# A change to a kernel

A Trainium2 kernel in Tile for eight cores. Each change is traced through the code before it is run; then its result is given, and at the end why.

## The inputs

From the reference program:

~~~python
kernel_name = 'mk_adaln_d1_jaxref_r8_900f2b'
~~~

The reference program's inputs, by name, type and shape, before any split over the cores:

~~~text
L0_attn_x: bfloat16 [8, 512, 128]
L0_attn_W_in: bfloat16 [384, 128]
L0_attn_W_zxbcdt: bfloat16 [772, 128]
L0_attn_conv_w: bfloat16 [512, 4]
L0_attn_conv_b: bfloat16 [512]
L0_attn_dt_bias: bfloat16 [4]
L0_attn_A_log: bfloat16 [4]
L0_attn_D_param: bfloat16 [4]
L0_attn_norm_pre_w: bfloat16 [128]
L0_attn_norm_gated_w: bfloat16 [256]
L0_attn_W_out: bfloat16 [128, 256]
L0_ffn_w_router: bfloat16 [128, 8]
L0_ffn_w1: bfloat16 [8, 128, 512]
L0_ffn_b1: bfloat16 [8, 512]
L0_ffn_w2: bfloat16 [8, 512, 128]
L0_ffn_b2: bfloat16 [8, 128]
L0_c: bfloat16 [8, 128]
L0_wmod: bfloat16 [128, 768]
~~~

## The kernel

This version passes the check below.

~~~python
import numpy as np
import ml_dtypes
import concourse.bass as bass
from concourse import mybir
from concourse.replica_groups import get_cc_xor_peer_info
F32 = mybir.dt.float32
BF16 = mybir.dt.bfloat16
ACT = mybir.ActivationFunctionType
ALU = mybir.AluOpType
AX = mybir.AxisListType
ET = mybir.EngineType
P = 128
T = 512
NT = 4
H = 4
NE = 8
EPS = 1e-5
LN_EXP = "natural_log_exp_and_others"
def input_shard_spec():
    core = ("core_a", "core_b", "hbm")
    return {"L0_attn_x": (core, None, None), "L0_c": (core, None)}
def _constants():
    ident = np.eye(P, dtype=np.float32)
    rot = np.zeros((P, P), np.float32)
    for o in range(P):
        rot[o ^ 4, o] = 1.0
    upper = np.triu(np.ones((P, P), np.float32))
    lower = np.tril(np.ones((P, P), np.float32), -1)
    mask = -32768.0 * lower
    consts = np.concatenate([ident, rot, upper, -upper, lower, mask], axis=1)
    inv = 1.0 / 10000.0 ** (np.arange(0, 8, 2, dtype=np.float32) / 8)
    freqs = np.arange(T, dtype=np.float32)[None, :] * inv[:, None]
    d = np.arange(P)
    cos = np.cos(freqs)[d % 4]
    sin = np.sin(freqs)[d % 4] * np.where((d % 8) < 4, -1.0, 1.0)[:, None]
    rope = np.concatenate([cos, sin], axis=1)
    return consts.astype(ml_dtypes.bfloat16), rope.astype(ml_dtypes.bfloat16)
def bc(ap, shape):
    return ap.to_broadcast(shape)
def kernel(tc, ins, outs):
    nc = tc.nc
    out = outs[0]
    consts_np, rope_np = _constants()
    consts_d = nc.inline_tensor(consts_np)
    rope_d = nc.inline_tensor(rope_np)
    V, S, G, PE, SP = nc.vector, nc.scalar, nc.gpsimd, nc.tensor, nc.sync
    A = lambda name: ins[name][:]
    with (
        tc.sbuf_pool(name="sb", bufs=1) as sb,
        tc.sbuf_pool(name="work", bufs=3) as wk,
        tc.psum_pool(name="ps", bufs=5) as ps,
        tc.psum_pool(name="pso", bufs=3) as pso,
        tc.manual_schedule(engines={ET.Activation, ET.DVE, ET.PE, ET.Pool, ET.SP}),
    ):
        def bank(dtype=F32, width=512, parts=P):
            return ps.tile([parts, width], dtype, tag="bank", name="bank")
        def obank(dtype=F32, width=512, parts=P):
            return pso.tile([parts, width], dtype, tag="obank", name="obank")
        def sbt(shape, dtype, name):
            return sb.tile(shape, dtype, name=name)
        x_sb = sbt([P, NT, P], BF16, "x_sb")
        cst = sbt([P, 6 * P], BF16, "cst")
        c_sb = sbt([P, 1], BF16, "c_sb")
        wmod = sbt([P, 6, P], BF16, "wmod")
        wq = sbt([P, P], BF16, "wq")
        rope = sbt([P, 2, T], BF16, "rope")
        wzx = sbt([P, 6, P], BF16, "wzx")
        wdt = sbt([H, P], BF16, "wdt")
        cw4 = sbt([4, T], BF16, "cw4")
        rows = sbt([6, P], BF16, "rows")
        npw = sbt([1, P], BF16, "npw")
        row1 = sbt([1, 12], BF16, "row1")
        wout = sbt([P, 2, P], BF16, "wout")
        w1 = sbt([P, NE, 512], BF16, "w1")
        w2 = sbt([P, NE, 4, P], BF16, "w2")
        b1 = sbt([NE, 512], BF16, "b1")
        b2 = sbt([NE, P], BF16, "b2")
        wr = sbt([P, NE], BF16, "wr")
        S.dma_start(out=cst[:], in_=consts_d[:])
        with nc.allow_non_contiguous_dma(reason="one column"):
            S.dma_start(out=c_sb[:], in_=A("L0_c").rearrange("o d -> d o"))
        SP.dma_start(out=x_sb[:].rearrange("p (a k) d -> p a k d", a=2), in_=A("L0_attn_x")[0].rearrange("(a p k) d -> p a k d", a=2, k=2))
        SP.dma_start(out=wmod[:], in_=A("L0_wmod").rearrange("k (m d) -> k m d", m=6))
        G.dma_start(out=wq[:], in_=A("L0_attn_W_in")[0:P, :])
        G.dma_start(out=cw4[:], in_=A("L0_attn_conv_w").rearrange("(j p) k -> j (p k)", j=4))
        SP.dma_start(out=npw[:], in_=A("L0_attn_norm_pre_w").unsqueeze(0))
        SP.dma_start(out=wzx[:], in_=A("L0_attn_W_zxbcdt")[0:768, :].rearrange("(j p) d -> p j d", p=P))
        SP.dma_start(out=wdt[:], in_=A("L0_attn_W_zxbcdt")[768:772, :])
        SP.dma_start(out=rope[:], in_=rope_d[:].rearrange("p (a t) -> p a t", a=2))
        G.dma_start(out=row1[:, 0:4], in_=A("L0_attn_dt_bias").unsqueeze(0))
        G.dma_start(out=row1[:, 4:8], in_=A("L0_attn_A_log").unsqueeze(0))
        G.dma_start(out=row1[:, 8:12], in_=A("L0_attn_D_param").unsqueeze(0))
        SP.dma_start(out=rows[0:2, :], in_=A("L0_attn_norm_gated_w").rearrange("(j p) -> j p", p=P))
        SP.dma_start(out=rows[2:6, :], in_=A("L0_attn_conv_b").rearrange("(j p) -> j p", p=P))
        SP.dma_start(out=wout[:], in_=A("L0_attn_W_out").rearrange("o (j f) -> o j f", j=2))
        SP.dma_start(out=wr[:], in_=A("L0_ffn_w_router"))
        SP.dma_start(out=b1[:], in_=A("L0_ffn_b1"))
        SP.dma_start(out=b2[:], in_=A("L0_ffn_b2"))
        for g in range(2):
            sl = slice(4 * g, 4 * g + 4)
            SP.dma_start(out=w2[:, sl], in_=A("L0_ffn_w2")[sl].rearrange("e (p c) d -> p e c d", p=P))
            SP.dma_start(out=w1[:, sl], in_=A("L0_ffn_w1")[sl].rearrange("e d h -> d e h"))
        ident, rot = cst[:, 0:P], cst[:, P:2 * P]
        upper, nupper, lower = cst[:, 2 * P:3 * P], cst[:, 3 * P:4 * P], cst[:, 4 * P:5 * P]
        mask = cst[:, 5 * P:6 * P]
        S.preload_act_table_set(LN_EXP)
        ones = sbt([P, P], BF16, "ones")
        V.memset(ones[:], 1.0)
        eps_t = sbt([P, 1], F32, "eps_t")
        V.memset(eps_t[:], EPS)
        one_t = sbt([P, 1], F32, "one_t")
        V.memset(one_t[:], 1.0)
        hp = sbt([P, 4 + T], BF16, "hp")
        G.memset(hp[:, 0:4], 0.0)
        eio = sbt([P, NE], F32, "eio")
        G.iota(eio[:], [[1, NE]], base=0, channel_multiplier=0, allow_small_or_imprecise_dtypes=True)
        def warm(n):
            w_ps = bank()
            for _ in range(n):
                PE.matmul(w_ps[:], ones[:], bc(ones[:, 0:1], [P, T]), start=True, stop=True)
        warm(6)
        st1 = sbt([P, NT, 6], F32, "st1")
        mv1 = sbt([P, NT, 2], F32, "mv1")
        sg = sbt([P, 1], F32, "sg")
        sc = sbt([P, 1], BF16, "sc")
        S.activation(sg[:], c_sb[:], ACT.Exp, scale=-1.0)
        V.bn_stats(st1[:, 0, :], x_sb[:, 0, :])
        V.bn_stats(st1[:, 1, :], x_sb[:, 1, :])
        V.bn_stats(st1[:, 2, :], x_sb[:, 2, :])
        V.tensor_scalar_add(sg[:], sg[:], 1.0)
        V.bn_stats(st1[:, 3, :], x_sb[:, 3, :])
        V.reciprocal(sg[:], sg[:])
        for t in range(NT):
            V.bn_aggr(mv1[:, t, :], st1[:, t, :])
        V.tensor_mul(sc[:], sg[:], c_sb[:])
        rs1 = sbt([P, NT, 1], F32, "rs1")
        S.activation(rs1[:], mv1[:, :, 1:2], ACT.Ln, bias=eps_t[:])
        S.activation(rs1[:], rs1[:], ACT.Exp, scale=-0.5)
        mod_ps = obank()
        for m in range(6):
            PE.matmul(mod_ps[:, m:m + 1], wmod[:, m, :], sc[:], start=True, stop=True)
        PE.matmul(mod_ps[:, P:2 * P], bc(sc[:], [P, P]), wmod[:, 5, :], start=True, stop=True)
        wqT_ps = bank()
        PE.matmul(wqT_ps[:, 0:2 * P], wq[:], cst[:, 0:2 * P], start=True, stop=True)
        cw_ps = obank()
        for k in range(4):
            PE.matmul(cw_ps[:, 4 * k:4 * k + 4], cw4[:, k::4], ident[0:4, 0:4], start=True, stop=True)
        wqT = sbt([P, 2, P], BF16, "wqT")
        S.activation(wqT[:].rearrange("p a d -> p (a d)"), wqT_ps[:, 0:2 * P], ACT.Copy)
        convf = sbt([P, 4, 4], F32, "convf")
        dtap = sbt([P, 4, 4, P], BF16, "dtap")
        wcT = sbt([P, 4, 4, P], BF16, "wcT")
        xn = sbt([P, NT, P], BF16, "xn")
        mod = sbt([P, 6], F32, "mod")
        scale1 = sbt([P, 2], F32, "scale1")
        hT = sbt([P, T], BF16, "hT")
        hT4 = hT[:].rearrange("d (a p k) -> d a k p", a=2, k=2)
        xnTs = [bank(BF16), bank(BF16)]
        for t in range(NT):
            V.tensor_scalar(xn[:, t, :], x_sb[:, t, :], mv1[:, t, 0:1], rs1[:, t, :], op0=ALU.subtract, op1=ALU.mult)
            PE.transpose(xnTs[t // 2][:, (t % 2) * P:(t % 2 + 1) * P], xn[:, t, :], ident)
            if t == 0:
                V.tensor_copy(mod[:], mod_ps[:, 0:6])
                V.tensor_copy(convf[:].rearrange("p k j -> p (k j)"), cw_ps[:, 0:16])
            if t == 1:
                V.tensor_scalar_add(scale1[:], mod[:, 1:5:3], 1.0)
        S.activation(hT4[:, 0], xnTs[0][:, 0:2 * P].rearrange("d (k p) -> d k p", k=2), ACT.Identity, scale=scale1[:, 0:1], bias=mod[:, 0:1])
        V.tensor_scalar(hT4[:, 1], xnTs[1][:, 0:2 * P].rearrange("d (k p) -> d k p", k=2), scale1[:, 0:1], mod[:, 0:1], op0=ALU.mult, op1=ALU.add)
        for j in (2, 3, 0, 1):
            G.tensor_tensor(dtap[:, j], bc(ident.unsqueeze(1), [P, 4, P]), bc(convf[:, :, j].unsqueeze(2), [P, 4, P]), op=ALU.mult)
        npw_ps = bank()
        PE.matmul(npw_ps[:, 0:1], npw[:], ones[0:1, 0:1], start=True, stop=True)
        npf = sbt([P, 1], F32, "npf")
        S.activation(npf[:], npw_ps[:, 0:1], ACT.Copy)
        wzT_ps = bank()
        for j in range(2):
            PE.matmul(wzT_ps[:, j * P:(j + 1) * P], wzx[:, j, :], ident, start=True, stop=True)
        PE.matmul(wzT_ps[:, 2 * P:2 * P + H], wdt[:], ident[0:H, 0:H], start=True, stop=True)
        wzT = sbt([P, 2 * P + H], BF16, "wzT")
        S.activation(wzT[:], wzT_ps[:, 0:2 * P + H], ACT.Copy, scale=npf[:])
        q2_ps = bank()
        PE.matmul(q2_ps[:], wqT[:, 1, :], hT[:], start=True, stop=True)
        q_ps = bank()
        PE.matmul(q_ps[:], wqT[:, 0, :], hT[:], start=True, stop=True)
        def tap_weights(j, on_act):
            pst = bank()
            PE.matmul(pst[:], wzx[:, 2 + j, :], dtap[:, j].rearrange("p k d -> p (k d)"), start=True, stop=True)
            dst = wcT[:, j].rearrange("p k d -> p (k d)")
            if on_act:
                S.activation(dst, pst[:], ACT.Copy, scale=npf[:])
            else:
                V.tensor_scalar_mul(dst, pst[:], npf[:])
        qq = sbt([P, T], BF16, "qq")
        S.activation(qq[:], q2_ps[:], ACT.Square)
        ra = sbt([P, T], BF16, "ra")
        rb = sbt([P, T], BF16, "rb")
        qT = sbt([P, T], BF16, "qT")
        V.tensor_mul(ra[:], q_ps[:], rope[:, 0, :])
        V.tensor_mul(rb[:], q2_ps[:], rope[:, 1, :])
        dt_ps = obank()
        rt = sbt([P, NT], F32, "rt")
        rtb = sbt([P, NT], BF16, "rtb")
        warm(1)
        for t in range(NT):
            PE.matmul(dt_ps[:, 16 + t:17 + t], qq[:, t * P:(t + 1) * P], ones[:, 0:1], start=True, stop=True)
        S.activation(rt[:], dt_ps[:, 16:20], ACT.Ln, bias=eps_t[:], scale=1.0 / P)
        S.activation(rtb[:], rt[:], ACT.Exp, scale=-0.5)
        tap_weights(2, True)
        prm_ps = obank()
        PE.matmul(prm_ps[:, 0:6], rows[:], ident[0:6, 0:6], start=True, stop=True)
        PE.matmul(prm_ps[:, 6:14], ones[0:1, :], row1[:, 0:8], start=True, stop=True)
        for q in range(2):
            PE.matmul(prm_ps[64 * q:64 * q + 64, 14:16], ones[0:1, 0:64], row1[:, 8 + q:12:2], start=True, stop=True)
        prf = sbt([P, 16], F32, "prf")
        S.activation(prf[:], prm_ps[:, 0:16], ACT.Copy)
        negA = sbt([P, H], F32, "negA")
        S.activation(negA[:], prf[:, 10:14], ACT.Exp)
        rq_ps = bank()
        for t in range(NT):
            PE.matmul(rq_ps[:, t * P:(t + 1) * P], bc(rtb[:, t:t + 1], [P, P]), ident, start=True, stop=True)
        for t in range(NT):
            for i, r in enumerate((ra, rb)):
                PE.matmul(dt_ps[:, t * H:(t + 1) * H], r[:, t * P:(t + 1) * P], wzT[:, 2 * P:2 * P + H], start=(i == 0), stop=(i == 1))
        tap_weights(3, True)
        warm(3)
        V.tensor_add(qT[:], ra[:], rb[:])
        dtr = sbt([P, NT, H], F32, "dtr")
        V.tensor_tensor(dtr[:], dt_ps[:, 0:16].rearrange("p (t h) -> p t h", h=H), bc(rtb[:].unsqueeze(2), [P, NT, H]), op=ALU.mult)
        V.tensor_tensor(dtr[:], dtr[:], bc(prf[:, 6:10].unsqueeze(1), [P, NT, H]), op=ALU.add)
        nab = sbt([P, NT, H], F32, "nab")
        V.scalar_tensor_tensor(nab[:], dtr[:], -1.0, dtr[:], op0=ALU.mult, op1=ALU.min)
        u = sbt([P, NT, H], F32, "u")
        S.activation(u[:], nab[:], ACT.Exp)
        l1p = sbt([P, NT, H], F32, "l1p")
        S.activation(l1p[:], u[:], ACT.Ln, bias=one_t[:])
        S.preload_act_table_set("silu_and_others")
        V.tensor_mul(hp[:, 4:], qT[:], rq_ps[:])
        tap_weights(0, False)
        tap_weights(1, False)
        lo_b = sbt([P, NT, H], F32, "lo_b")
        V.scalar_tensor_tensor(lo_b[:], u[:], -0.5, u[:], op0=ALU.mult, op1=ALU.mult)
        V.tensor_add(lo_b[:], lo_b[:], u[:])
        V.tensor_tensor(l1p[:], l1p[:], lo_b[:], op=ALU.max)
        V.tensor_tensor(l1p[:], l1p[:], u[:], op=ALU.min)
        dt = sbt([P, NT, H], F32, "dt")
        V.scalar_tensor_tensor(dt[:], dtr[:], 0.0, l1p[:], op0=ALU.max, op1=ALU.add)
        adt = sbt([P, NT, H], F32, "adt")
        V.scalar_tensor_tensor(adt[:], dt[:], -1.0, bc(negA[:].unsqueeze(1), [P, NT, H]), op0=ALU.mult, op1=ALU.mult)
        ah = sbt([P, NT, H], BF16, "ah")
        V.tensor_scalar_max(ah[:], adt[:], -120.0)
        gbr = sbt([P, P], F32, "gbr")
        S.activation(gbr[:], mod_ps[:, P:2 * P], ACT.Copy)
        def floored(dst, src, shape, name):
            sign = sbt(shape, F32, name + "_sign")
            pos = sbt(shape, F32, name + "_pos")
            neg = sbt(shape, F32, name + "_neg")
            G.tensor_scalar(sign[:], src, 0.0, None, op0=ALU.is_ge)
            G.tensor_scalar_max(pos[:], src, 0.25)
            G.tensor_scalar_min(neg[:], src, -0.25)
            G.tensor_tensor(pos[:], pos[:], neg[:], op=ALU.subtract)
            G.tensor_tensor(pos[:], pos[:], sign[:], op=ALU.mult)
            G.tensor_tensor(dst, pos[:], neg[:], op=ALU.add)
        gate = sbt([P, 1], F32, "gate")
        gbb = sbt([P, P], BF16, "gbb")
        dga = sbt([P, P], BF16, "dga")
        dD = sbt([P, 2, P], BF16, "dD")
        floored(gate[:], mod[:, 2:3], [P, 1], "ga")
        G.tensor_scalar_mul(dga[:], ident, gate[:])
        for j in range(2):
            G.tensor_scalar_mul(dD[:, j, :], ident, prf[:, 14 + j:15 + j])
        floored(gbb[:], gbr[:], [P, P], "gb")
        xbc = sbt([P, 4, T], BF16, "xbc")
        gz = sbt([P, 2, T], BF16, "gz")
        gd = sbt([P, NT, P], BF16, "gd")
        go = sbt([P, 6, P], BF16, "go")
        BT, CT = xbc[:, 2, :], xbc[:, 3, :]
        off0 = (0, 3, 5)
        def conv(j):
            cps = bank()
            for k in range(4):
                PE.matmul(cps[:], wcT[:, j, k, :], hp[:, 1 + k:1 + k + T], start=(k == 0), stop=(k == 3))
            S.activation(xbc[:, j, :], cps[:], ACT.Silu, bias=prf[:, 2 + j:3 + j])
        def zproj(j):
            zps = bank()
            PE.matmul(zps[:], wzT[:, j * P:(j + 1) * P], hp[:, 4:], start=True, stop=True)
            S.activation(gz[:, j, :], zps[:], ACT.Silu)
        def cb(c):
            g_ps = bank()
            PE.matmul(g_ps[:, 0:T - c * P], BT[:, c * P:(c + 1) * P], CT[:, c * P:], start=True, stop=True)
            V.tensor_copy(gd[:, c, :], g_ps[:, 0:P])
            if c < 3:
                V.tensor_copy(go[:, off0[c]:off0[c] + 3 - c, :], g_ps[:, P:T - c * P].rearrange("p (a l) -> p a l", l=P))
        for j in (2, 3, 0, 1):
            conv(j)
        woT_ps = bank()
        for j in range(2):
            PE.matmul(woT_ps[:, j * P:(j + 1) * P], wout[:, j, :], dga[:], start=True, stop=True)
        woT = sbt([P, 2, P], BF16, "woT")
        for j in range(2):
            V.tensor_scalar_mul(woT[:, j, :], woT_ps[:, j * P:(j + 1) * P], prf[:, j:j + 1])
        def tile_cols(t):
            a, k = divmod(t, 2)
            return slice(256 * a + k, 256 * a + 256, 2)
        xr_ps = bank()
        for t in range(NT):
            PE.matmul(xr_ps[:, t * P:(t + 1) * P], qT[:, tile_cols(t)], dga[:], start=True, stop=True)
        xr = sbt([P, NT, P], F32, "xr")
        V.tensor_add(xr[:].rearrange("p t d -> p (t d)"), xr_ps[:], x_sb[:].rearrange("p t d -> p (t d)"))
        zproj(0)
        cb(0)
        cb(1)
        zproj(1)
        cb(2)
        cb(3)
        S.preload_act_table_set(LN_EXP)
        pr_ps = obank()
        first = True
        def pair(dst, w, c0, n):
            nonlocal first
            PE.matmul(pr_ps[:, dst * H:(dst + n) * H], w, ah[:, c0:c0 + n, :].rearrange("p c h -> p (c h)"), start=first, stop=False, skip_group_check=True)
            first = False
        pair(0, lower, 0, 3)
        pair(3, lower, 0, 2)
        pair(3, ones[:], 1, 2)
        pair(5, lower, 0, 1)
        pair(5, ones[:], 1, 1)
        pair(5, ones[:], 2, 1)
        slot = {(0, 1): 0, (1, 2): 1, (2, 3): 2, (0, 2): 3, (1, 3): 4, (0, 3): 5}
        wp = sbt([P, 6, H], F32, "wp")
        S.activation(wp[:].rearrange("p a h -> p (a h)"), pr_ps[:, 0:24], ACT.Exp)
        E = sbt([P, NT, H, P], BF16, "E")
        M = sbt([P, NT, H, P], BF16, "M")
        def decay(c):
            d_ps = bank()
            d3 = d_ps[:].rearrange("p (h l) -> p h l", h=H)
            PE.matmul(d3, ident, bc(mask.unsqueeze(1), [P, H, P]), start=True, stop=False, skip_group_check=True)
            PE.matmul(d3, nupper, bc(ah[:, c, :].unsqueeze(2), [P, H, P]), start=False, stop=False, skip_group_check=True)
            for h in range(H):
                PE.matmul(d3[:, h, :], bc(ah[:, c, h:h + 1], [P, P]), upper, start=False, stop=(h == H - 1), skip_group_check=True)
            S.activation(E[:, c].rearrange("p h l -> p (h l)"), d_ps[:], ACT.Exp)
        def mask_cb(c):
            V.tensor_tensor(M[:, c], E[:, c], bc(gd[:, c, :].unsqueeze(1), [P, H, P]), op=ALU.mult)
        dl = [sbt([P, 2, P], BF16, "dl0"), sbt([P, 2, 2 * P], BF16, "dl1")]
        zs = ((1,), (2, 3))
        def decay_in(a):
            dl_ps = obank()
            n = len(zs[a])
            for j in range(2):
                for i, z in enumerate(zs[a]):
                    for q in range(2):
                        PE.matmul(dl_ps[64 * q:64 * q + 64, (j * n + i) * P:(j * n + i + 1) * P], bc(ah[:, z, 2 * j + q:2 * j + q + 1], [P, 64]), upper, start=True, stop=True)
            S.activation(dl[a][:].rearrange("p j l -> p (j l)"), dl_ps[:, 0:2 * n * P], ACT.Exp)
        xt = sbt([P, NT, H, 64], BF16, "xt")
        xd = sbt([P, NT, H, 64], BF16, "xd")
        xw = sbt([P, 6, H, 64], BF16, "xw")
        def transposed(a):
            xt_ps = pso.tile([P, 2, 2, P], BF16, tag="obank", name="xt_ps")
            for j in range(2):
                for k in range(2):
                    PE.transpose(xt_ps[:, k, j, :], xbc[:, j, (2 * a + k) * P:(2 * a + k + 1) * P], ident)
            V.tensor_copy(xt[:, 2 * a:2 * a + 2].rearrange("p c h e -> p (c h e)"), xt_ps[:].rearrange("p c j e -> p (c j e)"))
            G.tensor_tensor(xd[:, 2 * a:2 * a + 2].rearrange("p c h e -> p (c h) e"), xt[:, 2 * a:2 * a + 2].rearrange("p c h e -> p (c h) e"), bc(dt[:, 2 * a:2 * a + 2].rearrange("p c h -> p (c h)").unsqueeze(2), [P, 2 * H, 64]), op=ALU.mult)
        def scaled(eng, a, c, n):
            eng.tensor_tensor(xw[:, a:a + n].rearrange("p c h e -> p (c h) e"), xt[:, c:c + n].rearrange("p c h e -> p (c h) e"), bc(wp[:, a:a + n].rearrange("p c h -> p (c h)").unsqueeze(2), [P, n * H, 64]), op=ALU.mult)
        transposed(0)
        transposed(1)
        V.tensor_mul(wp[:, 0:3], wp[:, 0:3], dt[:, 0:3])
        V.tensor_mul(wp[:, 3:5], wp[:, 3:5], dt[:, 0:2])
        V.tensor_mul(wp[:, 5:6], wp[:, 5:6], dt[:, 0:1])
        scaled(V, 0, 0, 1)
        scaled(G, 3, 0, 2)
        scaled(G, 5, 0, 1)
        scaled(G, 1, 1, 2)
        decay(0)
        decay(1)
        decay_in(0)
        mask_cb(0)
        mask_cb(1)
        decay(2)
        decay(3)
        decay_in(1)
        w2g = sbt([P, NE, 4, P], BF16, "w2g")
        b2g = sbt([NE, P], BF16, "b2g")
        for e in range(NE):
            G.tensor_tensor(w2g[:, e], w2[:, e], bc(gbb[:].unsqueeze(1), [P, 4, P]), op=ALU.mult)
            if e == 1:
                G.tensor_mul(b2g[:], b2[:], gbb[0:NE, :])
        yg = [sbt([P, 2, 256], BF16, "yg%d" % a) for a in range(2)]
        ysq = [sbt([P, 2, 256], BF16, "ysq%d" % a) for a in range(2)]
        yo = [sbt([P, 2, len(zs[a]) * P], BF16, "yo%d" % a) for a in range(2)]
        y_bank = [None, None]
        def y_skip(a):
            y_ps = bank()
            y_bank[a] = y_ps[:].rearrange("p (j l) -> p j l", j=2)
            for j in range(2):
                PE.matmul(y_bank[a][:, j, :], dD[:, j, :], xbc[:, j, 256 * a:256 * a + 256], start=(j == 0), stop=False, skip_group_check=True)
        def y_off(a):
            o_ps = obank()
            n = len(zs[a])
            for j in range(2):
                for i, z in enumerate(zs[a]):
                    for c in range(z):
                        PE.matmul(o_ps[:, (j * n + i) * P:(j * n + i + 1) * P], xw[:, slot[(c, z)], 2 * j:2 * j + 2, :].rearrange("p h e -> p (h e)"), go[:, off0[c] + z - c - 1, :], start=(c == 0), stop=(c == z - 1))
            V.tensor_mul(yo[a][:].rearrange("p j l -> p (j l)"), o_ps[:, 0:2 * n * P], dl[a][:].rearrange("p j l -> p (j l)"))
        def y_diag(a):
            for j in range(2):
                for c in (2 * a, 2 * a + 1):
                    for q in range(2):
                        h = 2 * j + q
                        PE.matmul(y_bank[a][64 * q:64 * q + 64, j, (c - 2 * a) * P:(c - 2 * a + 1) * P], xd[:, c, h, :], M[:, c, h, :], start=False, stop=False, skip_group_check=True)
        def y_sum(a):
            PE.matmul(y_bank[a][:, :, 256 - len(zs[a]) * P:], ident, yo[a][:], start=False, stop=True, skip_group_check=True)
        def y_gate(a):
            V.tensor_mul(yg[a][:], y_bank[a], gz[:, :, 256 * a:256 * a + 256])
        a_bank, s_bank = [None, None], [None, None]
        def out_proj(a):
            a_bank[a] = bank()
            for k in range(2):
                for j in range(2):
                    PE.matmul(a_bank[a][:, k * P:(k + 1) * P], yg[a][:, j, k::2], woT[:, j, :], start=(j == 0), stop=(j == 1))
        def y_norm(a):
            s_bank[a] = obank()
            for k in range(2):
                for j in range(2):
                    PE.matmul(s_bank[a][:, k:k + 1], ysq[a][:, j, k::2], ones[:, 0:1], start=(j == 0), stop=(j == 1))
        rg = sbt([P, NT], F32, "rg")
        x1 = sbt([P, NT, P], F32, "x1")
        st2 = sbt([P, NT, 6], F32, "st2")
        mv2 = sbt([P, NT, 2], F32, "mv2")
        rs2 = sbt([P, NT], F32, "rs2")
        xn2 = sbt([P, NT, P], BF16, "xn2")
        h2T = [sbt([P, 256], BF16, "h2T%d" % a) for a in range(2)]
        mhalf = sbt([P, 2], F32, "mhalf")
        G.memset(mhalf[:], -0.5)
        def x1_half(a):
            for k in range(2):
                t = 2 * a + k
                V.scalar_tensor_tensor(x1[:, t, :], a_bank[a][:, k * P:(k + 1) * P], rg[:, t:t + 1], xr[:, t, :], op0=ALU.mult, op1=ALU.add)
        def stats(a):
            for t in (2 * a, 2 * a + 1):
                V.bn_stats(st2[:, t, :], x1[:, t, :])
            for t in (2 * a, 2 * a + 1):
                V.bn_aggr(mv2[:, t, :], st2[:, t, :])
        def normed(a):
            xnT2 = bank(BF16)
            for k in range(2):
                t = 2 * a + k
                V.tensor_scalar(xn2[:, t, :], x1[:, t, :], mv2[:, t, 0:1], rs2[:, t:t + 1], op0=ALU.subtract, op1=ALU.mult)
                PE.transpose(xnT2[:, k * P:(k + 1) * P], xn2[:, t, :], ident)
            return xnT2
        def h2_half(a, xnT2):
            V.tensor_scalar(h2T[a][:], xnT2[:, 0:256], scale1[:, 1:2], mod[:, 3:4], op0=ALU.mult, op1=ALU.add)
        y_skip(0)
        y_off(0)
        y_diag(0)
        y_sum(0)
        y_gate(0)
        S.activation(ysq[0][:], yg[0][:], ACT.Square)
        y_skip(1)
        y_off(1)
        mask_cb(2)
        mask_cb(3)
        out_proj(0)
        y_diag(1)
        y_norm(0)
        S.activation(rg[:, 0:2], s_bank[0][:, 0:2], ACT.Ln, bias=eps_t[:], scale=1.0 / 256)
        S.activation(rg[:, 0:2], rg[:, 0:2], ACT.Exp, scale=-0.5)
        y_sum(1)
        x1_half(0)
        stats(0)
        S.activation(rs2[:, 0:2], mv2[:, 0:2, 1], ACT.Ln, bias=eps_t[:])
        S.activation(rs2[:, 0:2], rs2[:, 0:2], ACT.Exp, scale=-0.5)
        S.preload_act_table(ACT.Gelu_apprx_tanh)
        y_gate(1)
        out_proj(1)
        warm(4)
        xnT2 = normed(0)
        V.tensor_mul(ysq[1][:], yg[1][:], yg[1][:])
        h2_half(0, xnT2)
        y_norm(1)
        b1_ps = pso.tile([P, 4, NE], F32, tag="obank", name="b1_ps")
        for c in range(4):
            PE.matmul(b1_ps[:, c, :], b1[:, c::4], ident[0:NE, 0:NE], start=True, stop=True)
        b1f = sbt([P, 4, NE], F32, "b1f")
        V.tensor_copy(b1f[:], b1_ps[:])
        V.tensor_scalar(rg[:, 2:4], s_bank[1][:, 0:2], 1.0 / 256, EPS, op0=ALU.mult, op1=ALU.add)
        G.tensor_tensor(rg[:, 2:4], rg[:, 2:4], mhalf[:], op=ALU.pow)
        lg = sbt([P, NT, NE], F32, "lg")
        top = sbt([P, NT, 8], F32, "top")
        tix = sbt([P, NT, 8], mybir.dt.uint32, "tix")
        ex = sbt([P, NT, NE], F32, "ex")
        exd = sbt([P, NT, NE], F32, "exd")
        th = sbt([P, NT, NE], F32, "th")
        den = sbt([P, NT, 1], F32, "den")
        tif = sbt([P, NT, 2], F32, "tif")
        sel = sbt([P, NT, NE], F32, "sel")
        sel2 = sbt([P, NT, NE], F32, "sel2")
        wgt = sbt([P, NT, NE], F32, "wgt")
        wgb = sbt([P, NT, NE], BF16, "wgb")
        wT = [sbt([NE, 256], BF16, "wT%d" % a) for a in range(2)]
        acc = sbt([P, NT, P], F32, "acc")
        def router_a(a):
            s2 = slice(2 * a, 2 * a + 2)
            lg_ps = obank()
            for k in range(2):
                PE.matmul(lg_ps[:, k * NE:(k + 1) * NE], h2T[a][:, k * P:(k + 1) * P], wr[:], start=True, stop=True)
            V.tensor_copy(lg[:, s2].rearrange("p t e -> p (t e)"), lg_ps[:, 0:2 * NE])
            for t in (2 * a, 2 * a + 1):
                V.max(top[:, t, :], lg[:, t, :])
            for t in (2 * a, 2 * a + 1):
                V.max_index(tix[:, t, :], top[:, t, :], lg[:, t, :])
            V.tensor_tensor(ex[:, s2], lg[:, s2], bc(top[:, s2, 0:1], [P, 2, NE]), op=ALU.subtract)
            V.tensor_copy(tif[:, s2], tix[:, s2, 0:2])
            S.activation(th[:, s2].rearrange("p t e -> p (t e)"), ex[:, s2].rearrange("p t e -> p (t e)"), ACT.Tanh, scale=0.5)
        def router_b(a):
            s2 = slice(2 * a, 2 * a + 2)
            eio3 = bc(eio[:].unsqueeze(1), [P, 2, NE])
            V.tensor_scalar(exd[:, s2], th[:, s2], -1.0, 1.0, op0=ALU.mult, op1=ALU.add)
            V.tensor_tensor(sel[:, s2], eio3, bc(tif[:, s2, 0:1], [P, 2, NE]), op=ALU.is_equal)
            V.reciprocal(exd[:, s2], exd[:, s2])
            V.tensor_tensor(sel2[:, s2], eio3, bc(tif[:, s2, 1:2], [P, 2, NE]), op=ALU.is_equal)
            V.scalar_tensor_tensor(ex[:, s2], th[:, s2], 1.0, exd[:, s2], op0=ALU.add, op1=ALU.mult)
            V.tensor_add(sel[:, s2], sel[:, s2], sel2[:, s2])
            V.reduce_sum(den[:, s2], ex[:, s2], axis=AX.X)
            V.tensor_mul(sel[:, s2], sel[:, s2], ex[:, s2])
            V.reciprocal(den[:, s2], den[:, s2])
            V.tensor_tensor(wgt[:, s2], sel[:, s2], bc(den[:, s2], [P, 2, NE]), op=ALU.mult)
            V.tensor_copy(wgb[:, s2], wgt[:, s2])
        def router_c1(a):
            wT_ps = pso.tile([NE, 256], BF16, tag="obank", name="wT_ps")
            for k in range(2):
                PE.transpose(wT_ps[:, k * P:(k + 1) * P], wgb[:, 2 * a + k, :], ident)
            V.tensor_copy(wT[a][:], wT_ps[:])
        def router_c2(a):
            bb_ps = obank()
            for k in range(2):
                PE.matmul(bb_ps[:, k * P:(k + 1) * P], wT[a][:, k * P:(k + 1) * P], b2g[:], start=True, stop=True)
            V.tensor_add(acc[:, 2 * a:2 * a + 2].rearrange("p t d -> p (t d)"), bb_ps[:, 0:256], x1[:, 2 * a:2 * a + 2].rearrange("p t d -> p (t d)"))
        mine = [sbt([P, 2, P], BF16, "mine%d" % a) for a in range(2)]
        EARLY = 2
        steps = [(0, e, c) for e in range(EARLY) for c in range(4)]
        steps += [(2, e, c) for e in range(EARLY, NE) for c in range(4)]
        steps += [(1, e, c) for e in range(EARLY) for c in range(4)]
        hts = {}
        o_cur = None
        def up(part, e, c):
            h_ps = bank()
            ht = wk.tile([P, T], BF16, tag="ht%d" % c, name="ht")
            n = 512 if part == 2 else 256
            for a in ((0, 1) if part == 2 else (part,)):
                o = 256 * a if part == 2 else 0
                PE.matmul(h_ps[:, o:o + 256], w1[:, e, c::4], h2T[a][:], start=True, stop=True)
            S.activation(ht[:, 0:n], h_ps[:, 0:n], ACT.Gelu_apprx_tanh, bias=b1f[:, c, e:e + 1])
            hts[(part, e, c)] = ht
        def down(part, e, c):
            nonlocal o_cur
            if c == 0:
                o_cur = obank()
            ht = hts.pop((part, e, c))
            tiles = range(4) if part == 2 else range(2)
            for t in tiles:
                PE.matmul(o_cur[:, t * P:(t + 1) * P], ht[:, t * P:(t + 1) * P], w2g[:, e, c, :], start=(c == 0 and t == 0), stop=(c == 3), skip_group_check=True)
            if c == 3:
                for i in tiles:
                    t = i + 2 * (part == 1)
                    last = (e == NE - 1 and t < 2) or (part == 1 and e == EARLY - 1)
                    dst = mine[t // 2][:, t % 2, :] if last else acc[:, t, :]
                    V.scalar_tensor_tensor(dst, o_cur[:, i * P:(i + 1) * P], wgt[:, t, e:e + 1], acc[:, t, :], op0=ALU.mult, op1=ALU.add)
        pend = 0
        def downs(n):
            nonlocal pend
            for _ in range(n):
                down(*steps[pend])
                pend += 1
        for i, step in enumerate(steps):
            if i == 8:
                h2_half(1, xnT2)
            up(*step)
            if i == 1:
                router_a(0)
                x1_half(1)
                stats(1)
                V.tensor_scalar_add(rs2[:, 2:4], mv2[:, 2:4, 1], EPS)
                G.tensor_tensor(rs2[:, 2:4], rs2[:, 2:4], mhalf[:], op=ALU.pow)
                router_b(0)
            if i == 6:
                router_c1(0)
                xnT2 = normed(1)
                router_c2(0)
            if i == 9:
                router_a(1)
                router_b(1)
            if i == 12:
                router_c1(1)
            if i == 13:
                router_c2(1)
            if i >= 7:
                downs(1)
                if i % 4 == 0 and i - pend > 3:
                    downs(1)
        downs(len(steps) - pend)
        every = [sbt([P, 8, 256], BF16, "every%d" % a) for a in range(2)]
        flat = [m[:].rearrange("p k d -> p (k d)") for m in mine]
        out4 = out.rearrange("b (a p k) d -> a p b (k d)", a=2, k=2)
        with tc.collective(replica_groups=[list(range(8))], shared_outs=[ev[:] for ev in every], sems=2) as cc:
            for arm in tc.SwitchCoreId([ET.Pool, ET.SP], n=128):
                r = arm.logical % 8
                base = arm.logical - r
                if r:
                    peer = get_cc_xor_peer_info(arm.logical, r)
                    for a in range(2):
                        cc.remote_dma(every[a][:, r, :], flat[a], remote_sem=cc.sems[a], pid=peer.peer_pid, routing_id=peer.peer_routing_id, dma_engine_mask=peer.peer_dma_mask)
                else:
                    cc.wait_entry_barrier(synchronizes=[ev[:] for ev in every])
                    n = 0
                    for q in range(1, 8):
                        n += bin(get_cc_xor_peer_info(base + q, q).peer_dma_mask).count("1")
                    for a in range(2):
                        SP.dma_start(out=out4[a, :, 0, :], in_=flat[a])
                        cc.wait_inc(cc.sems[a], n, acquire=[every[a][:]])
                        SP.dma_start(out=out4[a, :, 1:8, :], in_=every[a][:, 1:8, :])
~~~

## The check

Each version is built for the chip and then run in the instruction-level simulator with its race detector on. The run must end, and the outputs must be finite and agree with the reference within bounds. A version can fail by a data race, a semaphore race, a deadlock, NaN or inf, wrong values, a read of memory that it has not written, or a refusal by the build. The simulator fills memory that was never written with NaN and refuses most reads of bytes that still belong to an earlier tile. Tile gives a tile its slot at its first write; tiles of one tag take their slots in the order in which the code first writes them, while other ready work may be reordered; a deadlock over slots is found when the kernel is built.

## Change 1, to the kernel above

~~~diff
--- before.py
+++ after.py
@@ -26,8 +26,8 @@
         rot[o ^ 4, o] = 1.0
     upper = np.triu(np.ones((P, P), np.float32))
     lower = np.tril(np.ones((P, P), np.float32), -1)
-    mask = -32768.0 * lower
-    consts = np.concatenate([ident, rot, upper, -upper, lower, mask], axis=1)
+    shift = np.eye(P, k=-1, dtype=np.float32) * 32768.0
+    consts = np.concatenate([ident, rot, upper, -upper, lower, shift], axis=1)
     inv = 1.0 / 10000.0 ** (np.arange(0, 8, 2, dtype=np.float32) / 8)
     freqs = np.arange(T, dtype=np.float32)[None, :] * inv[:, None]
     d = np.arange(P)
@@ -48,8 +48,9 @@
     with (
         tc.sbuf_pool(name="sb", bufs=1) as sb,
         tc.sbuf_pool(name="work", bufs=3) as wk,
-        tc.psum_pool(name="ps", bufs=5) as ps,
+        tc.psum_pool(name="ps", bufs=4) as ps,
         tc.psum_pool(name="pso", bufs=3) as pso,
+        tc.psum_pool(name="psw", bufs=1) as psw,
         tc.manual_schedule(engines={ET.Activation, ET.DVE, ET.PE, ET.Pool, ET.SP}),
     ):
         def bank(dtype=F32, width=512, parts=P):
@@ -76,10 +77,10 @@
         b1 = sbt([NE, 512], BF16, "b1")
         b2 = sbt([NE, P], BF16, "b2")
         wr = sbt([P, NE], BF16, "wr")
+        SP.dma_start(out=x_sb[:].rearrange("p (a k) d -> p a k d", a=2), in_=A("L0_attn_x")[0].rearrange("(a p k) d -> p a k d", a=2, k=2))
         S.dma_start(out=cst[:], in_=consts_d[:])
         with nc.allow_non_contiguous_dma(reason="one column"):
-            S.dma_start(out=c_sb[:], in_=A("L0_c").rearrange("o d -> d o"))
-        SP.dma_start(out=x_sb[:].rearrange("p (a k) d -> p a k d", a=2), in_=A("L0_attn_x")[0].rearrange("(a p k) d -> p a k d", a=2, k=2))
+            SP.dma_start(out=c_sb[:], in_=A("L0_c").rearrange("o d -> d o"))
         SP.dma_start(out=wmod[:], in_=A("L0_wmod").rearrange("k (m d) -> k m d", m=6))
         G.dma_start(out=wq[:], in_=A("L0_attn_W_in")[0:P, :])
         G.dma_start(out=cw4[:], in_=A("L0_attn_conv_w").rearrange("(j p) k -> j (p k)", j=4))
@@ -102,23 +103,25 @@
             SP.dma_start(out=w1[:, sl], in_=A("L0_ffn_w1")[sl].rearrange("e d h -> d e h"))
         ident, rot = cst[:, 0:P], cst[:, P:2 * P]
         upper, nupper, lower = cst[:, 2 * P:3 * P], cst[:, 3 * P:4 * P], cst[:, 4 * P:5 * P]
-        mask = cst[:, 5 * P:6 * P]
+        shift = cst[:, 5 * P:6 * P]
         S.preload_act_table_set(LN_EXP)
         ones = sbt([P, P], BF16, "ones")
         V.memset(ones[:], 1.0)
         eps_t = sbt([P, 1], F32, "eps_t")
         V.memset(eps_t[:], EPS)
+        mhalf = sbt([P, 2], F32, "mhalf")
+        V.memset(mhalf[:], -0.5)
         one_t = sbt([P, 1], F32, "one_t")
         V.memset(one_t[:], 1.0)
         hp = sbt([P, 4 + T], BF16, "hp")
         G.memset(hp[:, 0:4], 0.0)
         eio = sbt([P, NE], F32, "eio")
         G.iota(eio[:], [[1, NE]], base=0, channel_multiplier=0, allow_small_or_imprecise_dtypes=True)
+        w_ps = psw.tile([P, T], F32, name="w_ps")
         def warm(n):
-            w_ps = bank()
             for _ in range(n):
                 PE.matmul(w_ps[:], ones[:], bc(ones[:, 0:1], [P, T]), start=True, stop=True)
-        warm(6)
+        warm(8)
         st1 = sbt([P, NT, 6], F32, "st1")
         mv1 = sbt([P, NT, 2], F32, "mv1")
         sg = sbt([P, 1], F32, "sg")
@@ -147,6 +150,8 @@
             PE.matmul(cw_ps[:, 4 * k:4 * k + 4], cw4[:, k::4], ident[0:4, 0:4], start=True, stop=True)
         wqT = sbt([P, 2, P], BF16, "wqT")
         S.activation(wqT[:].rearrange("p a d -> p (a d)"), wqT_ps[:, 0:2 * P], ACT.Copy)
+        gbr = sbt([P, P], F32, "gbr")
+        S.activation(gbr[:], mod_ps[:, P:2 * P], ACT.Copy)
         convf = sbt([P, 4, 4], F32, "convf")
         dtap = sbt([P, 4, 4, P], BF16, "dtap")
         wcT = sbt([P, 4, 4, P], BF16, "wcT")
@@ -156,14 +161,13 @@
         hT = sbt([P, T], BF16, "hT")
         hT4 = hT[:].rearrange("d (a p k) -> d a k p", a=2, k=2)
         xnTs = [bank(BF16), bank(BF16)]
+        V.tensor_copy(mod[:], mod_ps[:, 0:6])
+        V.tensor_scalar_add(scale1[:], mod[:, 1:5:3], 1.0)
         for t in range(NT):
             V.tensor_scalar(xn[:, t, :], x_sb[:, t, :], mv1[:, t, 0:1], rs1[:, t, :], op0=ALU.subtract, op1=ALU.mult)
             PE.transpose(xnTs[t // 2][:, (t % 2) * P:(t % 2 + 1) * P], xn[:, t, :], ident)
-            if t == 0:
-                V.tensor_copy(mod[:], mod_ps[:, 0:6])
+            if t == 1:
                 V.tensor_copy(convf[:].rearrange("p k j -> p (k j)"), cw_ps[:, 0:16])
-            if t == 1:
-                V.tensor_scalar_add(scale1[:], mod[:, 1:5:3], 1.0)
         S.activation(hT4[:, 0], xnTs[0][:, 0:2 * P].rearrange("d (k p) -> d k p", k=2), ACT.Identity, scale=scale1[:, 0:1], bias=mod[:, 0:1])
         V.tensor_scalar(hT4[:, 1], xnTs[1][:, 0:2 * P].rearrange("d (k p) -> d k p", k=2), scale1[:, 0:1], mod[:, 0:1], op0=ALU.mult, op1=ALU.add)
         for j in (2, 3, 0, 1):
@@ -178,13 +182,26 @@
         PE.matmul(wzT_ps[:, 2 * P:2 * P + H], wdt[:], ident[0:H, 0:H], start=True, stop=True)
         wzT = sbt([P, 2 * P + H], BF16, "wzT")
         S.activation(wzT[:], wzT_ps[:, 0:2 * P + H], ACT.Copy, scale=npf[:])
+        warm(2)
         q2_ps = bank()
         PE.matmul(q2_ps[:], wqT[:, 1, :], hT[:], start=True, stop=True)
         q_ps = bank()
         PE.matmul(q_ps[:], wqT[:, 0, :], hT[:], start=True, stop=True)
-        def tap_weights(j, on_act):
-            pst = bank()
+        prm_ps = obank()
+        PE.matmul(prm_ps[:, 0:6], rows[:], ident[0:6, 0:6], start=True, stop=True)
+        PE.matmul(prm_ps[:, 6:14], ones[0:1, :], row1[:, 0:8], start=True, stop=True)
+        for q in range(2):
+            PE.matmul(prm_ps[64 * q:64 * q + 64, 14:16], ones[0:1, 0:64], row1[:, 8 + q:12:2], start=True, stop=True)
+        prf = sbt([P, 16], F32, "prf")
+        S.activation(prf[:], prm_ps[:, 0:16], ACT.Copy)
+        negA = sbt([P, H], F32, "negA")
+        S.activation(negA[:], prf[:, 10:14], ACT.Exp)
+        def tap_matmul(j):
+            pst = obank()
             PE.matmul(pst[:], wzx[:, 2 + j, :], dtap[:, j].rearrange("p k d -> p (k d)"), start=True, stop=True)
+            return pst
+        def tap_weights(j, on_act, pst=None):
+            pst = pst or tap_matmul(j)
             dst = wcT[:, j].rearrange("p k d -> p (k d)")
             if on_act:
                 S.activation(dst, pst[:], ACT.Copy, scale=npf[:])
@@ -206,23 +223,15 @@
         S.activation(rt[:], dt_ps[:, 16:20], ACT.Ln, bias=eps_t[:], scale=1.0 / P)
         S.activation(rtb[:], rt[:], ACT.Exp, scale=-0.5)
         tap_weights(2, True)
-        prm_ps = obank()
-        PE.matmul(prm_ps[:, 0:6], rows[:], ident[0:6, 0:6], start=True, stop=True)
-        PE.matmul(prm_ps[:, 6:14], ones[0:1, :], row1[:, 0:8], start=True, stop=True)
-        for q in range(2):
-            PE.matmul(prm_ps[64 * q:64 * q + 64, 14:16], ones[0:1, 0:64], row1[:, 8 + q:12:2], start=True, stop=True)
-        prf = sbt([P, 16], F32, "prf")
-        S.activation(prf[:], prm_ps[:, 0:16], ACT.Copy)
-        negA = sbt([P, H], F32, "negA")
-        S.activation(negA[:], prf[:, 10:14], ACT.Exp)
+        tap_weights(3, True)
         rq_ps = bank()
         for t in range(NT):
             PE.matmul(rq_ps[:, t * P:(t + 1) * P], bc(rtb[:, t:t + 1], [P, P]), ident, start=True, stop=True)
         for t in range(NT):
             for i, r in enumerate((ra, rb)):
                 PE.matmul(dt_ps[:, t * H:(t + 1) * H], r[:, t * P:(t + 1) * P], wzT[:, 2 * P:2 * P + H], start=(i == 0), stop=(i == 1))
-        tap_weights(3, True)
-        warm(3)
+        pst0, pst1 = tap_matmul(0), tap_matmul(1)
+        warm(1)
         V.tensor_add(qT[:], ra[:], rb[:])
         dtr = sbt([P, NT, H], F32, "dtr")
         V.tensor_tensor(dtr[:], dt_ps[:, 0:16].rearrange("p (t h) -> p t h", h=H), bc(rtb[:].unsqueeze(2), [P, NT, H]), op=ALU.mult)
@@ -235,8 +244,8 @@
         S.activation(l1p[:], u[:], ACT.Ln, bias=one_t[:])
         S.preload_act_table_set("silu_and_others")
         V.tensor_mul(hp[:, 4:], qT[:], rq_ps[:])
-        tap_weights(0, False)
-        tap_weights(1, False)
+        tap_weights(0, False, pst0)
+        tap_weights(1, False, pst1)
         lo_b = sbt([P, NT, H], F32, "lo_b")
         V.scalar_tensor_tensor(lo_b[:], u[:], -0.5, u[:], op0=ALU.mult, op1=ALU.mult)
         V.tensor_add(lo_b[:], lo_b[:], u[:])
@@ -248,8 +257,9 @@
         V.scalar_tensor_tensor(adt[:], dt[:], -1.0, bc(negA[:].unsqueeze(1), [P, NT, H]), op0=ALU.mult, op1=ALU.mult)
         ah = sbt([P, NT, H], BF16, "ah")
         V.tensor_scalar_max(ah[:], adt[:], -120.0)
-        gbr = sbt([P, P], F32, "gbr")
-        S.activation(gbr[:], mod_ps[:, P:2 * P], ACT.Copy)
+        ahm = sbt([P, NT, H, P], BF16, "ahm")
+        for c in range(NT):
+            V.tensor_tensor(ahm[:, c], bc(shift.unsqueeze(1), [P, H, P]), bc(ah[:, c, :].unsqueeze(2), [P, H, P]), op=ALU.add)
         def floored(dst, src, shape, name):
             sign = sbt(shape, F32, name + "_sign")
             pos = sbt(shape, F32, name + "_pos")
@@ -307,12 +317,26 @@
         xr = sbt([P, NT, P], F32, "xr")
         V.tensor_add(xr[:].rearrange("p t d -> p (t d)"), xr_ps[:], x_sb[:].rearrange("p t d -> p (t d)"))
         zproj(0)
+        zproj(1)
+        S.preload_act_table_set(LN_EXP)
+        xt = sbt([P, NT, H, 64], BF16, "xt")
+        xd = sbt([P, NT, H, 64], BF16, "xd")
+        xw = sbt([P, 6, H, 64], BF16, "xw")
+        def transposed(a):
+            xt_ps = pso.tile([P, 2, 2, P], BF16, tag="obank", name="xt_ps")
+            for j in range(2):
+                for k in range(2):
+                    PE.transpose(xt_ps[:, k, j, :], xbc[:, j, (2 * a + k) * P:(2 * a + k + 1) * P], ident)
+            V.tensor_copy(xt[:, 2 * a:2 * a + 2].rearrange("p c h e -> p (c h e)"), xt_ps[:].rearrange("p c j e -> p (c j e)"))
+            G.tensor_tensor(xd[:, 2 * a:2 * a + 2].rearrange("p c h e -> p (c h) e"), xt[:, 2 * a:2 * a + 2].rearrange("p c h e -> p (c h) e"), bc(dt[:, 2 * a:2 * a + 2].rearrange("p c h -> p (c h)").unsqueeze(2), [P, 2 * H, 64]), op=ALU.mult)
+        def scaled(eng, a, c, n):
+            eng.tensor_tensor(xw[:, a:a + n].rearrange("p c h e -> p (c h) e"), xt[:, c:c + n].rearrange("p c h e -> p (c h) e"), bc(wp[:, a:a + n].rearrange("p c h -> p (c h)").unsqueeze(2), [P, n * H, 64]), op=ALU.mult)
         cb(0)
+        transposed(0)
+        transposed(1)
         cb(1)
-        zproj(1)
         cb(2)
         cb(3)
-        S.preload_act_table_set(LN_EXP)
         pr_ps = obank()
         first = True
         def pair(dst, w, c0, n):
@@ -333,8 +357,7 @@
         def decay(c):
             d_ps = bank()
             d3 = d_ps[:].rearrange("p (h l) -> p h l", h=H)
-            PE.matmul(d3, ident, bc(mask.unsqueeze(1), [P, H, P]), start=True, stop=False, skip_group_check=True)
-            PE.matmul(d3, nupper, bc(ah[:, c, :].unsqueeze(2), [P, H, P]), start=False, stop=False, skip_group_check=True)
+            PE.matmul(d3, nupper, ahm[:, c], start=True, stop=False, skip_group_check=True)
             for h in range(H):
                 PE.matmul(d3[:, h, :], bc(ah[:, c, h:h + 1], [P, P]), upper, start=False, stop=(h == H - 1), skip_group_check=True)
             S.activation(E[:, c].rearrange("p h l -> p (h l)"), d_ps[:], ACT.Exp)
@@ -350,20 +373,6 @@
                     for q in range(2):
                         PE.matmul(dl_ps[64 * q:64 * q + 64, (j * n + i) * P:(j * n + i + 1) * P], bc(ah[:, z, 2 * j + q:2 * j + q + 1], [P, 64]), upper, start=True, stop=True)
             S.activation(dl[a][:].rearrange("p j l -> p (j l)"), dl_ps[:, 0:2 * n * P], ACT.Exp)
-        xt = sbt([P, NT, H, 64], BF16, "xt")
-        xd = sbt([P, NT, H, 64], BF16, "xd")
-        xw = sbt([P, 6, H, 64], BF16, "xw")
-        def transposed(a):
-            xt_ps = pso.tile([P, 2, 2, P], BF16, tag="obank", name="xt_ps")
-            for j in range(2):
-                for k in range(2):
-                    PE.transpose(xt_ps[:, k, j, :], xbc[:, j, (2 * a + k) * P:(2 * a + k + 1) * P], ident)
-            V.tensor_copy(xt[:, 2 * a:2 * a + 2].rearrange("p c h e -> p (c h e)"), xt_ps[:].rearrange("p c j e -> p (c j e)"))
-            G.tensor_tensor(xd[:, 2 * a:2 * a + 2].rearrange("p c h e -> p (c h) e"), xt[:, 2 * a:2 * a + 2].rearrange("p c h e -> p (c h) e"), bc(dt[:, 2 * a:2 * a + 2].rearrange("p c h -> p (c h)").unsqueeze(2), [P, 2 * H, 64]), op=ALU.mult)
-        def scaled(eng, a, c, n):
-            eng.tensor_tensor(xw[:, a:a + n].rearrange("p c h e -> p (c h) e"), xt[:, c:c + n].rearrange("p c h e -> p (c h) e"), bc(wp[:, a:a + n].rearrange("p c h -> p (c h)").unsqueeze(2), [P, n * H, 64]), op=ALU.mult)
-        transposed(0)
-        transposed(1)
         V.tensor_mul(wp[:, 0:3], wp[:, 0:3], dt[:, 0:3])
         V.tensor_mul(wp[:, 3:5], wp[:, 3:5], dt[:, 0:2])
         V.tensor_mul(wp[:, 5:6], wp[:, 5:6], dt[:, 0:1])
@@ -376,9 +385,6 @@
         decay_in(0)
         mask_cb(0)
         mask_cb(1)
-        decay(2)
-        decay(3)
-        decay_in(1)
         w2g = sbt([P, NE, 4, P], BF16, "w2g")
         b2g = sbt([NE, P], BF16, "b2g")
         for e in range(NE):
@@ -430,8 +436,6 @@
         rs2 = sbt([P, NT], F32, "rs2")
         xn2 = sbt([P, NT, P], BF16, "xn2")
         h2T = [sbt([P, 256], BF16, "h2T%d" % a) for a in range(2)]
-        mhalf = sbt([P, 2], F32, "mhalf")
-        G.memset(mhalf[:], -0.5)
         def x1_half(a):
             for k in range(2):
                 t = 2 * a + k
@@ -450,21 +454,26 @@
             return xnT2
         def h2_half(a, xnT2):
             V.tensor_scalar(h2T[a][:], xnT2[:, 0:256], scale1[:, 1:2], mod[:, 3:4], op0=ALU.mult, op1=ALU.add)
+        decay(2)
+        y_off(0)
         y_skip(0)
-        y_off(0)
+        decay(3)
+        decay_in(1)
         y_diag(0)
+        mask_cb(2)
         y_sum(0)
+        warm(2)
         y_gate(0)
         S.activation(ysq[0][:], yg[0][:], ACT.Square)
+        mask_cb(3)
         y_skip(1)
         y_off(1)
-        mask_cb(2)
-        mask_cb(3)
         out_proj(0)
         y_diag(1)
         y_norm(0)
         S.activation(rg[:, 0:2], s_bank[0][:, 0:2], ACT.Ln, bias=eps_t[:], scale=1.0 / 256)
         S.activation(rg[:, 0:2], rg[:, 0:2], ACT.Exp, scale=-0.5)
+        warm(1)
         y_sum(1)
         x1_half(0)
         stats(0)
@@ -472,17 +481,17 @@
         S.activation(rs2[:, 0:2], rs2[:, 0:2], ACT.Exp, scale=-0.5)
         S.preload_act_table(ACT.Gelu_apprx_tanh)
         y_gate(1)
-        out_proj(1)
-        warm(4)
-        xnT2 = normed(0)
-        V.tensor_mul(ysq[1][:], yg[1][:], yg[1][:])
-        h2_half(0, xnT2)
-        y_norm(1)
         b1_ps = pso.tile([P, 4, NE], F32, tag="obank", name="b1_ps")
         for c in range(4):
             PE.matmul(b1_ps[:, c, :], b1[:, c::4], ident[0:NE, 0:NE], start=True, stop=True)
         b1f = sbt([P, 4, NE], F32, "b1f")
+        warm(4)
+        out_proj(1)
+        xnT2 = normed(0)
+        V.tensor_mul(ysq[1][:], yg[1][:], yg[1][:])
         V.tensor_copy(b1f[:], b1_ps[:])
+        h2_half(0, xnT2)
+        y_norm(1)
         V.tensor_scalar(rg[:, 2:4], s_bank[1][:, 0:2], 1.0 / 256, EPS, op0=ALU.mult, op1=ALU.add)
         G.tensor_tensor(rg[:, 2:4], rg[:, 2:4], mhalf[:], op=ALU.pow)
         lg = sbt([P, NT, NE], F32, "lg")
@@ -537,7 +546,7 @@
                 PE.matmul(bb_ps[:, k * P:(k + 1) * P], wT[a][:, k * P:(k + 1) * P], b2g[:], start=True, stop=True)
             V.tensor_add(acc[:, 2 * a:2 * a + 2].rearrange("p t d -> p (t d)"), bb_ps[:, 0:256], x1[:, 2 * a:2 * a + 2].rearrange("p t d -> p (t d)"))
         mine = [sbt([P, 2, P], BF16, "mine%d" % a) for a in range(2)]
-        EARLY = 2
+        EARLY = 3
         steps = [(0, e, c) for e in range(EARLY) for c in range(4)]
         steps += [(2, e, c) for e in range(EARLY, NE) for c in range(4)]
         steps += [(1, e, c) for e in range(EARLY) for c in range(4)]
@@ -573,8 +582,6 @@
                 down(*steps[pend])
                 pend += 1
         for i, step in enumerate(steps):
-            if i == 8:
-                h2_half(1, xnT2)
             up(*step)
             if i == 1:
                 router_a(0)
@@ -583,21 +590,23 @@
                 V.tensor_scalar_add(rs2[:, 2:4], mv2[:, 2:4, 1], EPS)
                 G.tensor_tensor(rs2[:, 2:4], rs2[:, 2:4], mhalf[:], op=ALU.pow)
                 router_b(0)
-            if i == 6:
+            if i == 8:
                 router_c1(0)
-                xnT2 = normed(1)
+            if i == 9:
                 router_c2(0)
-            if i == 9:
+            if i >= 6:
+                downs(1)
+            if i == 11:
+                h2_half(1, normed(1))
+            if i == 14:
                 router_a(1)
                 router_b(1)
-            if i == 12:
+            if i == 18:
                 router_c1(1)
-            if i == 13:
+            if i == 19:
                 router_c2(1)
-            if i >= 7:
+            if i >= 20 and i % 6 == 0 and i - pend > 2:
                 downs(1)
-                if i % 4 == 0 and i - pend > 3:
-                    downs(1)
         downs(len(steps) - pend)
         every = [sbt([P, 8, 256], BF16, "every%d" % a) for a in range(2)]
         flat = [m[:].rearrange("p k d -> p (k d)") for m in mine]
~~~

### Trace

1. The hunks in order.
 - `mask` becomes `shift`, 32768 on the first subdiagonal, in the same columns of `cst`.
 - Pool `ps` goes from 5 to 4 buffers, and `psw` (1 buffer) holds one permanent `w_ps`.
 - The `x_sb` load moves up, and the `c_sb` load moves from S to SP.
 - `mhalf` is set on V at the top instead of on G later.
 - `warm` counts change.
 - `gbr`, `mod` and `scale1` move earlier; `convf` is copied at t == 1.
 - The `prm_ps`/`prf`/`negA` block moves up. Tap matmuls go to tag `obank`; taps 0 and 1 are issued ahead of their copies.
 - New `ahm` [P, 4, 4, P] BF16; `decay` loses its identity matmul.
 - `zproj(1)`, the table load and `transposed` move up; `decay(2)`, `decay(3)`, `decay_in(1)` and the masks move down among the y steps.
 - `b1_ps` moves up, its copy stays after `ysq[1]`.
 - `EARLY` is 3, and the loop indices change.

2. PSUM space: `ps` 4 + `pso` 3 + `psw` 1 = 8 banks. `w_ps` is [128, 512] F32, which is 2 KiB, one bank. The Trainium skill's PSUM page gives 8 banks of 2 KiB per partition, so it fits exactly. SBUF growth is `ahm`, 4·4·128·2 = 4096 bytes; the large tiles (w1, w2, w2g at 8 KiB each) leave the total far below 208 KiB.

3. Does the new mask give the same exponent? `np.eye(P, k=-1)` is one at [p, p-1], so `shift[p, l]` is 32768 where p = l + 1. `nupper[p, i]` is -1 for p <= i. The first matmul gives -cum(i) - 32768·[l+1 <= i], which masks i > l, exactly the strict lower triangle. For l = 127 no row exists and no i exceeds it.

4. `ahm` is BF16, and 32768 + ah rounds in steps of 128 or 256. Does that spoil live entries? The rounded element sits at p = l + 1. It enters only where i >= l + 1, which is masked; elsewhere its weight is 0 and the value is finite. In masked entries -cum(i) + cum(l) is at most 127·120 = 15240 because of `V.tensor_scalar_max(ah[:], adt[:], -120.0)`. The sum stays below about -17000 and Exp gives 0. The values hold.

5. Accumulation in `decay`: `PE.matmul(d3, nupper, ahm[:, c], start=True...)` covers all 512 columns and all partitions, and the four per-head matmuls with start=False add. `V.tensor_tensor(ahm[:, c], ...)` takes two SBUF inputs from partition 0 and writes SBUF, and runs after `ah` on V. It is legal and written before its read.

6. Do `obank` slots (3) lock early on? First writes run: mod, cw, prm, dt, pst2, pst3, pst0, pst1, xt0, xt1, pr.
 - mod is freed by the `mod` copy on V and `gbr` on S, both issued before the dt matmuls matter; cw by `convf`; prm by `prf`.
 - pst0 and pst1 take the slots freed by S copies of taps 2 and 3, which wait only on earlier PE work, `npf` and `dtap`.
 - dt's second writes go to the same tile, before pst0 on PE.
 - V then reads dt in `dtr`, later pst0 and pst1 in `tap_weights(0, False, pst0)`. V's `hp` multiply ahead of them needs `rq_ps`, issued earlier on PE.
 - xt0 to pr wait on those V reads only. No cycle.

7. `pst = pst or tap_matmul(j)` tests a tile's truth. Nothing printed makes a tile false; were one false, another matmul into a fresh tile would still give the right data.

8. `bank` slots (4), first writes: wqT, xnT0, xnT1, npw, wzT, q2, q, rq, conv 2, 3, 0, 1, woT, xr, z0, z1, cb0 to cb3, decay0, decay1, decay2, y0, decay3, y1, a0, a1, xnT2, h0, h1, h2.
 - wzT needs the `wqT` S copy, which precedes it on S. q2 and q need hT anyway, so xnT0 and xnT1 are free.
 - rq takes npw's or xnT1's place, both free by then; conv1 takes rq's after the `hp` multiply that conv needs anyway.
 - y0 follows cb3 and decay3 follows decay0, each freed by V or S work already issued.
 - The slots for a1, xnT2, h0 and h1 are, in some order, decay3's, freed by S Exp, y0's, freed by `y_gate(0)`, a0's, freed by `x1_half(0)`, and y1's, freed by `y_gate(1)`.
 - h2 may need a1's, freed by `x1_half(1)` on V, issued at i == 1 after `router_a(0)`. That V work needs the logits, which precede up(2) on PE, and `rg[:, 2:4]` from G, which depends on `y_norm(1)`, also earlier. No cycle.

9. Later `obank` tiles: dl0, o0, dl1, o1, s0, b1, s1, lg0. dl1 and dl0 are freed by S Exp, o0 and o1 by the `yo` multiplies, s0 by S Ln. b1 is freed by the V copy after `ysq[1]`; V's wait for `yg[1]` rests on `y_sum(1)`, earlier on PE. s1 can take o1's slot. It closes.

10. Y order: `y_off(0)` needs `xw` and `go`, both produced earlier. `y_diag(0)` reads M[0], M[1] from `mask_cb(0)`, `mask_cb(1)`, and follows `y_skip(0)`, whose first matmul starts the bank. `y_diag(1)` comes after `mask_cb(2)` and `mask_cb(3)`, which follow `decay(2)` and `decay(3)`. `decay_in(1)` precedes `y_off(1)`, which multiplies by `dl[1]`.

11. Activation sets: `zproj(1)` uses Silu before the reload of LN_EXP; `wp`, E and dl use Exp after it. `prf`, `negA` and S taps 2 and 3 precede the silu load; taps 0 and 1 are on V. The Gelu load comes after the last `rs2` Exp.

12. The expert loop: 12 + 20 + 12 = 44 steps. Part 2 begins at i = 12; `h2_half(1, normed(1))` is at i = 11, so `h2T[1]` is written first. From i = 6, `downs(1)` does step i - 6. Step 3 (c == 3) falls at i = 9 and reads `acc`; `router_c2(0)` stands just before `downs(1)` in that trip. Step 15 falls at i = 21 and reads acc of t = 2, 3; `router_c2(1)` is at 19 and `router_b(1)` at 14.

13. Extra downs: at i = 24, 30 and 36 the lag is 5, 4, 3, each above 2; at 42 it is 2, so none. After i = 43 `pend` is 41 and three remain. `hts.pop` always finds its entry. At most 6 or so `ht` tiles are outstanding against 12 slots.

14. `obank` in the loop: O0 at i = 6, wT at 8, bb at 9, O1 at 10, O2 at 14 before lg1, O3 at 18 before wT1, bb1 at 19. At most three are live (O3, wT1, bb1), and O3 ends at i = 21. The last writes: expert 7 for t < 2 fills `mine[0]`, and part 1 expert 2 fills `mine[1]`, each once, after all other experts.

15. `warm` writes only `w_ps`, from PE alone and never read. `mhalf` on V precedes its G reads, and Tile supplies that wait. Reads of `mod_ps` by V and S share a bank; the Trainium skill's PSUM page makes overlap a collision, but Tile orders same-tensor bank pairs. The collective block is unchanged.

16. No fault was found. The riskiest access is the rounded `ahm` in the decay exponent, closed by the zero weight of `nupper` wherever i <= l; next is `acc` at i = 9, closed by `router_c2(0)` standing before `downs(1)`. The forecast is a pass.

Verdict before the run: it passes the check (chance of passing: 88 in 100).

### Result

The version passed the check.

## Why change 1 passed

A near version read memory that it had not written, or went out of bounds:

~~~text
concourse.bass_interp.WorkerFailure: Worker process crashed during simulation: 1 (exit code 1), 2 (exit code 1), 3 (exit code 1), 4 (exit code 1), 5 (exit code 1), 6 (exit code 1), 7 (exit code 1), 8 (exit code 1)
Worker 1 raised RuntimeError: Attempt to read data for sbuf tensor acc_645 (id: 118) accessed memory that's uninitialized
(The other workers' errors are in this exception's `raised`, and on stderr.)
~~~

From that version to this one:

~~~diff
--- before.py
+++ after.py
@@ -591,10 +591,10 @@
                 G.tensor_tensor(rs2[:, 2:4], rs2[:, 2:4], mhalf[:], op=ALU.pow)
                 router_b(0)
+            if i == 8:
+                router_c1(0)
+            if i == 9:
+                router_c2(0)
             if i >= 6:
                 downs(1)
-            if i == 9:
-                router_c1(0)
-            if i == 10:
-                router_c2(0)
             if i == 11:
                 h2_half(1, normed(1))
~~~

The easiest place to break is the first finishing `down` of part 0. With `if i >= 6: downs(1)`, trip i runs step i - 6, so step 3 (expert 0, c == 3) runs in trip 9. Its `V.scalar_tensor_tensor(dst, o_cur[...], wgt[:, t, e:e + 1], acc[:, t, :], ...)` reads `acc` for t = 0 and 1. The only earlier writer is the `V.tensor_add(acc[:, 2 * a:2 * a + 2]...)` in `router_c2(0)`. Here `if i == 9: router_c2(0)` stands above `downs(1)`, so the write is traced first.

In the near version `router_c2(0)` stands at `i == 10`, below `downs(1)`. The read in trip 9 then precedes any write, and the message says so: sbuf tensor `acc_645` "accessed memory that's uninitialized". The message names the tensor, not the instruction; the order of the code leaves that read as the first.

The rule is in the check's text and the message: a version can fail by a read of memory that it has not written, as the near version did by this read of `acc`. Tile orders conflicting accesses by the order traced, so it cannot move a later write ahead of an earlier read of the same bytes.

The other half is safe too: `router_c2(1)` in trip 19 precedes step 15 in trip 21.

The trace in hindsight. The forecast was right. Step 12 decided it: step 3 at i = 9, `router_c2(0)` just before it.

Step 8 closes whichever free slot each tile takes: the slots of decay3, y0, a0 and y1 are all freed before `out_proj(1)` writes a1, which needs `yg[1]`.

Step 6 is too sure in "pst0 and pst1 take the slots freed by S copies of taps 2 and 3": one of them may take dt's slot, freed by the `dtr` read on V, and xt0 may then take the slot left over, freed by an S copy. It closes all the same, since dt's matmuls stand before pst0 on PE.

Step 1 is false in saying that the masks move down: `mask_cb(0)` and `mask_cb(1)` stay, and `mask_cb(2)` and `mask_cb(3)` move up, to stand before `y_skip(1)`. Nothing rests on it.

Step 8's list stops at h2 and so has one xnT2; a second tile comes from `normed(1)` at i == 11, after `x1_half(1)`.

The pass settles the doubts over slots and the rounded `ahm`. It does not show whether a tile tests true in step 7, which holds either way. It settles nothing about the chip.

To carry over. When calls in a software-pipelined loop are moved or the lag is changed, work out the trip in which the first accumulating read falls, and check that the initial write of the accumulator is issued above it in that same trip or earlier.
